# A change to a kernel

A Trainium2 kernel in raw Bass for eight cores. Each change is traced through the code before it is run; then its result is given, and at the end why.

## The inputs

From the reference program:

~~~python
kernel_name = 'mk_seq_postln_d1_jaxref_1024_ce3937'
def setup_inputs(seed: int = 0):
    np.random.seed(seed)
    _w = jnp.asarray
    def _L0_attn_setup():
        import jax, jax.numpy as jnp
        import numpy as np
        HEADS = 16
        NUM_CHUNKS = 8
        key = jax.random.key(seed)
        ks = jax.random.split(key, 6)
        B, T, C = (4, 4096, 1024)
        s = 1.0 / np.sqrt(C)
        x = jax.random.normal(ks[0], (B, T, C), jnp.float32)
        Wqkv = jax.random.normal(ks[1], (3 * C, C), jnp.float32) * s
        Wout = jax.random.normal(ks[2], (C, C), jnp.float32) * s
        bout = jnp.zeros((C,), jnp.float32)
        Wl1 = jax.random.normal(ks[3], (64, 1), jnp.float32)
        bl1 = jnp.zeros((64,), jnp.float32)
        Wl2 = jax.random.normal(ks[4], (HEADS, 64), jnp.float32) * 0.125
        bl2 = jnp.zeros((HEADS,), jnp.float32)
        return dict(x=x, Wqkv=Wqkv, Wout=Wout, bout=bout, Wl1=Wl1, bl1=bl1, Wl2=Wl2, bl2=bl2)
    _L0_attn_in = _L0_attn_setup()
    def _L0_ffn_setup():
        import jax, jax.numpy as jnp
        import numpy as np
        E = 8
        key = jax.random.key(seed)
        k0, k1, k2, k3 = jax.random.split(key, 4)
        B, S, H, F = (4, 4096, 1024, 4096)
        x = jax.random.normal(k0, (B, S, H), jnp.float32)
        Wr = jax.random.normal(k1, (E, H), jnp.float32) * 0.02
        W1 = jax.random.normal(k2, (E, H, F), jnp.float32) * 0.02
        b1 = jnp.zeros((E, F), jnp.float32)
        W2 = jax.random.normal(k3, (E, F, H), jnp.float32) * 0.02
        b2 = jnp.zeros((E, H), jnp.float32)
        return {'x': x, 'Wr': Wr, 'W1': W1, 'b1': b1, 'W2': W2, 'b2': b2}
    _L0_ffn_in = _L0_ffn_setup()
    _d = {
        "L0_attn_x": _L0_attn_in["x"],
        "L0_attn_Wqkv": _L0_attn_in["Wqkv"],
        "L0_attn_Wout": _L0_attn_in["Wout"],
        "L0_attn_bout": _L0_attn_in["bout"],
        "L0_attn_Wl1": _L0_attn_in["Wl1"],
        "L0_attn_bl1": _L0_attn_in["bl1"],
        "L0_attn_Wl2": _L0_attn_in["Wl2"],
        "L0_attn_bl2": _L0_attn_in["bl2"],
        "L0_ffn_Wr": _L0_ffn_in["Wr"],
        "L0_ffn_W1": _L0_ffn_in["W1"],
        "L0_ffn_b1": _L0_ffn_in["b1"],
        "L0_ffn_W2": _L0_ffn_in["W2"],
        "L0_ffn_b2": _L0_ffn_in["b2"],
    }
    _x0 = _d["L0_attn_x"]
    _d["L0_attn_x"] = jax.random.normal(jax.random.fold_in(jax.random.key(seed), 1), (8, 2048, 1024), dtype=_x0.dtype)
    del _x0
    return _d
~~~

## The kernel

This version passes the check below.

~~~python
import numpy as np
import ml_dtypes
import concourse.bass as bass
import concourse.mybir as mybir
from concourse.bass_utils import run_bass_kernel_spmd
F32 = mybir.dt.float32
BF16 = mybir.dt.bfloat16
I32 = mybir.dt.int32
AF = mybir.ActivationFunctionType
ALU = mybir.AluOpType
AX = mybir.AxisListType
T = 2048
C = 1024
H = 16
FF = 4096
NE = 8
EPS = 1e-5
MAGIC = 0x5F1FFFF9
K1 = 0.703952253
K2 = 2.38924456
NP = 32
NU = 64
NT = 16
HS = 70
SEM_NAMES = (
    "cst", "lc", "c_id", "bout_in", "b2_in", "pos", "iota", "logpos", "h1", "small",
    "lam_mm", "lam", "lam0", "lsplit", "c_sel",
    "tr_mm", "tr_out", "b6_mm", "b6_out", "b7_mm", "b7_out", "sc_mm", "av_mm", "av_out",
    "mx", "ex", "rc", "psc", "xb", "bn", "mv", "lnv", "rs", "nw", "nrm", "nrmb",
    "h_mm", "gelu", "y_mm", "z2", "rt_mm", "rt_sb", "rtt_mm", "rsm", "rex", "p7", "nmr",
    "x1id", "xb2", "bn2", "mv2", "lnv2", "rs2", "nrm2",
) + tuple(f"wq{j}" for j in range(8)) + tuple(f"wk{j}" for j in range(8)) \
  + tuple(f"wv{n}" for n in range(4)) + tuple(f"wo{n}" for n in range(4)) \
  + tuple(f"xt{b}{n}" for b in range(2) for n in range(4)) \
  + tuple(f"lam_in{i}" for i in range(4)) \
  + tuple(f"xr_in{i}" for i in range(6)) + tuple(f"z_st{i}" for i in range(6)) \
  + tuple(f"w1img{i}" for i in range(4)) + tuple(f"w2img{i}" for i in range(8)) \
  + tuple(f"w1_in{i}" for i in range(4)) + tuple(f"w2_in{i}" for i in range(8)) \
  + tuple(f"x1_in{i}" for i in range(2)) + tuple(f"out{i}" for i in range(4))
WO_HS = [23 + 2 * w for w in range(16)] + [57, 59, 61, 63, 64, 65, 66, 67]
WO_BY_HS = {i: w for w, i in enumerate(WO_HS)}
LN1_HS = [WO_HS[2 * t + 1] + 1 for t in range(12)]
LN1_BY_HS = {i: t for t, i in enumerate(LN1_HS)}
Z1_STEP = {(i + 1) // 2: t for t, i in enumerate(LN1_HS[:11])}
X1_BY_HS = {i + 2: t for t, i in enumerate(LN1_HS[:11])}
SLOT = [(t + 2) % 6 for t in range(NT)]
TURN = [SLOT[:t].count(SLOT[t]) for t in range(NT)]
def x_chunk_at(i):
    s, r = divmod(i - 2, 16)
    return (s + 1, r // 2) if 1 <= s <= 2 and r in (0, 2, 4, 6) else None
TR_USERS = []
B6_USERS = []
B7_USERS = []
for i in range(HS):
    g, odd = divmod(i, 2)
    if i >= 6:
        TR_USERS.append(("t", i - 6))
    if not odd:
        if g < NP:
            B6_USERS.append(("q", g))
            B7_USERS += [("l", g), ("k", g)]
    else:
        if g == 0:
            B6_USERS.append(("v", 0))
        if g + 1 < NP:
            B6_USERS.append(("v", g + 1))
    if i in WO_BY_HS:
        B7_USERS.append(("wo", WO_BY_HS[i]))
    if i in X1_BY_HS:
        TR_USERS.append(("x1", X1_BY_HS[i]))
B7_USERS += [("wo", w) for w in range(24, 32)]
TR_USERS += [("x1", t) for t in range(11, 16)]
TR_AT = {b: n + 1 for n, b in enumerate(TR_USERS)}
B6_AT = {b: n + 1 for n, b in enumerate(B6_USERS)}
B7_AT = {b: n + 1 for n, b in enumerate(B7_USERS)}
def build_nc():
    nc = bass.Bass("TRN2", target_bir_lowering=False, dynamic_dma_scratch_size=16384)
    x_d = nc.dram_tensor("x", [T, C], F32, kind="ExternalInput")
    xt_d = nc.dram_tensor("xt", [4, 128, 4096], F32, kind="ExternalInput")
    wqk_d = nc.dram_tensor("wqk", [16, 128, 1024], F32, kind="ExternalInput")
    wv_d = nc.dram_tensor("wv", [4, 128, 2048], F32, kind="ExternalInput")
    wo_d = nc.dram_tensor("wo", [4, 128, 2048], F32, kind="ExternalInput")
    bout_d = nc.dram_tensor("bout", [C], F32, kind="ExternalInput")
    cst_d = nc.dram_tensor("cst", [128, 160], F32, kind="ExternalInput")
    lc_d = nc.dram_tensor("lc", [128, 88], F32, kind="ExternalInput")
    w1_d = nc.dram_tensor("w1", [C, FF], F32, kind="ExternalInput")
    w2_d = nc.dram_tensor("w2", [FF, C], F32, kind="ExternalInput")
    b2_d = nc.dram_tensor("b2", [C], F32, kind="ExternalInput")
    out_d = nc.dram_tensor("out", [T, C], F32, kind="ExternalOutput")
    w1img_d = nc.dram_tensor("w1img", [128, 32768], BF16, kind="Internal")
    w2img_d = nc.dram_tensor("w2img", [128, 32768], BF16, kind="Internal")
    z1_d = nc.dram_tensor("z1d", [T, C], F32, kind="Internal")
    sel_np = np.zeros((64, 8, 2, 64), dtype=ml_dtypes.bfloat16)
    for j in range(48):
        sel_np[j, (j % 16) // 2, j % 2, :] = 1.0
    sel_d = nc.inline_tensor(sel_np.reshape(64, 1024), name="csel")
    ident_bf_d = nc.inline_tensor(np.eye(128, dtype=ml_dtypes.bfloat16), name="cidbf")
    A = nc.alloc_sbuf_tensor
    at = nc.alloc_sbuf_tensor_at
    identbf = A("identbf", [128, 128], BF16)
    cst = A("cst_sb", [128, 160], F32)
    wrT = A("wrT", [128, 64], BF16)
    mv = A("mv", [128, 32], F32)
    rstd = A("rstd", [128, 16], F32)
    nmr = A("nmr", [128, 16], F32)
    p7 = A("p7", [128, 16], F32)
    bns = A("bns", [128, 24], F32)
    mv2 = A("mv2", [128, 4], F32)
    rs2 = A("rs2", [128, 2], F32)
    lnt = A("lnt", [128, 4], F32)
    posb = A("posb", [128, 8], F32)
    nm = A("nm", [128, 8], F32)
    sm = A("sm", [128, 8], F32)
    rr = A("rr", [128, 8], F32)
    rst = A("rst", [128, 48], F32)
    lsc = A("lsc", [128, 512], F32)
    x1T = A("x1T", [128, 16384], BF16)
    w1f = A("w1f", [128, 8192], BF16)
    wqkvT = A("wqkvT", [128, 24576], BF16)
    hT = A("hT", [128, 16384], BF16)
    w2sb = A("w2sb", [128, 32768], BF16)
    bbc = A("bbc", [128, 1024], F32)
    xres = A("xres", [128, 2048], F32)
    a_x1T = nc.lookup_mloc(x1T).addr
    a_w1f = nc.lookup_mloc(w1f).addr
    a_wq = nc.lookup_mloc(wqkvT).addr
    a_h = nc.lookup_mloc(hT).addr
    a_w2 = nc.lookup_mloc(w2sb).addr
    w1r = at("w1r", [128, 24576], BF16, offset=a_wq)
    xT = at("xT", [128, 8192], BF16, offset=a_h)
    qT = at("qT", [128, 2048], BF16, offset=a_h + 16384)
    kT = at("kT", [128, 2048], BF16, offset=a_h + 20480)
    vtok = at("vtok", [128, 4096], BF16, offset=a_h + 24576)
    pex = at("pex", [128, 4096], BF16, offset=a_w2)
    pts = at("pts", [128, 2048], BF16, offset=a_w2 + 8192)
    lams = at("lams", [128, 1024], F32, offset=a_w2 + 12288)
    lamq = at("lamq", [64, 2048], BF16, offset=a_w2 + 20480)
    sel = at("sel", [64, 1024], BF16, offset=a_w2 + 24576)
    x1bf = at("x1bf", [128, 2048], BF16, offset=a_w2 + 28672)
    woT = at("woT", [128, 8192], BF16, offset=a_w2 + 32768)
    aoT = at("aoT", [128, 8192], BF16, offset=a_w2 + 49152)
    xring = at("xring", [128, 4096], F32, offset=a_w1f)
    h1 = at("h1", [64, 2048], F32, offset=a_x1T)
    lamrow = at("lamrow", [16, 2048], F32, offset=a_x1T + 8192)
    iota = at("iota_sb", [64, 512], F32, offset=a_x1T + 16384)
    lc = at("lc_sb", [128, 88], F32, offset=a_x1T + 18432)
    lhi = at("lhi", [16, 2048], BF16, offset=a_x1T + 20480)
    lmid = at("lmid", [16, 2048], BF16, offset=a_x1T + 24576)
    llo = at("llo", [16, 2048], BF16, offset=a_x1T + 28672)
    wl1col, bl1col, bl2col = lc[0:64, 16:17], lc[0:64, 17:18], lc[0:16, 18:19]
    identf = cst[:, 32:160]
    sc_ps = nc.alloc_psum_tensor("sc_ps", [128, 2048], F32)
    tr_ps = nc.alloc_psum_tensor("tr_ps", [128, 1024], BF16)
    av_ps = nc.alloc_psum_tensor("av_ps", [128, 512], F32)
    b6_ps = nc.alloc_psum_tensor("b6_ps", [128, 512], F32)
    b7_ps = nc.alloc_psum_tensor("b7_ps", [128, 512], F32)
    y_ps = (tr_ps[:, :].bitcast(F32), av_ps[:, :], b6_ps[:, :], b7_ps[:, :])
    sem = {s: nc.alloc_semaphore(name=s) for s in SEM_NAMES}
    def ap(t, row, np_, p0, c0, *dims):
        return bass.AP(t, p0 * row + c0, [[row, np_], *[list(d) for d in dims]])
    def xa(t, jh=None):
        buf, o = (xring, SLOT[t] * 1024) if SLOT[t] < 4 else (xres, (SLOT[t] - 4) * 1024)
        if jh is None:
            return buf[:, o:o + 1024]
        return buf[:, o + jh * 512:o + jh * 512 + 512]
    def xf(t, jh=None):
        o = (t % 2) * 1024
        if jh is None:
            return xres[:, o:o + 1024]
        return xres[:, o + jh * 512:o + jh * 512 + 512]
    def rows(d, t):
        return bass.AP(d, t * 128 * 1024, [[1024, 128], [1, 1024]])
    def w1_at(f, cc):
        fb, f8 = divmod(f, 8)
        if fb == 3:
            return w1f[:, cc * 1024 + f8 * 128:cc * 1024 + f8 * 128 + 128]
        o = fb * 8192 + cc * 1024 + f8 * 128
        return w1r[:, o:o + 128]
    W2_PLACE = (0, 1, 2, 4, 5, 6, 7, 3)
    def w2_at(f, jh):
        o = W2_PLACE[f // 4] * 4096 + (f % 4) * 1024 + jh * 512
        return w2sb[:, o:o + 512]
    def sync_program(e):
        e.dma_start(cst[:, :], cst_d.ap()).then_inc(sem["cst"], 16)
        e.dma_start(identbf[:, :], ident_bf_d.ap()).then_inc(sem["c_id"], 16)
        e.dma_start(sel[:, :], sel_d.ap()).then_inc(sem["c_sel"], 16)
        e.wait_ge(sem["lam0"], 1)
        for s in range(4):
            e.wait_ge(sem["lsplit"], 4 * s + 4)
            for n, part in enumerate((lhi, lmid, llo)):
                e.dma_start(ap(lamq, 2048, 16, 16 * n, s * 512, (1, 512)),
                            ap(part, 2048, 16, 0, s * 512, (1, 512))).then_inc(sem[f"lam_in{s}"], 16)
        e.dma_start(bbc[:, :], bass.AP(bout_d, 0, [[0, 128], [1, 1024]])).then_inc(sem["bout_in"], 16)
        for step in range(36):
            if 5 <= step < 11:
                e.wait_ge(sem["b7_out"], B7_AT[("k", step)])
                xa_load(e, step - 5)
            if step in Z1_STEP:
                z1_store(e, Z1_STEP[step])
            if step - 3 in Z1_STEP and Z1_STEP[step - 3] + 6 < NT:
                xa_load(e, Z1_STEP[step - 3] + 6)
            if step == 31:
                e.wait_ge(sem["b6_mm"], B6_AT[("v", 31)])
                e.wait_ge(sem["b7_mm"], B7_AT[("k", 31)])
                for fb in range(3):
                    e.wait_ge(sem[f"w1img{fb}"], 128)
                    e.dma_start(w1r[:, fb * 8192:fb * 8192 + 8192],
                                bass.AP(w1img_d, fb * 8192, [[32768, 128], [1, 8192]])).then_inc(sem[f"w1_in{fb}"], 16)
        for t in range(11, 14):
            z1_store(e, t)
        e.wait_ge(sem["nrmb"], 2)
        for t in range(10, 14):
            e.wait_ge(sem[f"z_st{SLOT[t]}"], 16 * (TURN[t] + 1))
        e.wait_ge(sem["w1img3"], 128)
        e.dma_start(w1f[:, :], bass.AP(w1img_d, 3 * 8192, [[32768, 128], [1, 8192]])).then_inc(sem["w1_in3"], 16)
        z1_store(e, 14)
        e.wait_ge(sem["b7_mm"], B7_AT[("wo", 31)])
        for n in range(3, 7):
            w2_load(e, n)
        z1_store(e, 15)
        e.wait_ge(sem["xb"], 16)
        e.dma_start(bbc[:, :], bass.AP(b2_d, 0, [[0, 128], [1, 1024]])).then_inc(sem["b2_in"], 16)
        e.wait_ge(sem["tr_mm"], TR_AT[("x1", 15)])
        w2_load(e, 7)
        for t in range(2):
            e.wait_ge(sem["nrmb"], 3 + t)
            e.wait_ge(sem[f"z_st{SLOT[14 + t]}"], 16 * (TURN[14 + t] + 1))
            e.dma_start(xf(t), rows(z1_d, t)).then_inc(sem[f"x1_in{t}"], 16)
        for t in range(NT):
            for jh in range(2):
                e.wait_ge(sem["nrm2"], 2 * t + jh + 1)
                e.dma_start(bass.AP(out_d, t * 128 * 1024 + jh * 512, [[1024, 128], [1, 512]]),
                            xf(t, jh)).then_inc(sem[f"out{2 * (t % 2) + jh}"], 16)
            if t + 2 < NT:
                e.wait_ge(sem[f"out{2 * (t % 2)}"], 16 * (t // 2 + 1))
                e.wait_ge(sem[f"out{2 * (t % 2) + 1}"], 16 * (t // 2 + 1))
                e.dma_start(xf(t), rows(z1_d, t + 2)).then_inc(sem[f"x1_in{t % 2}"], 16)
        for n in range(4):
            e.wait_ge(sem[f"out{n}"], 128)
        e.nop()
    def z1_store(e, t):
        e.wait_ge(sem["b7_out"], B7_AT[("wo", 2 * t + 1)])
        e.dma_start(rows(z1_d, t), xa(t)).then_inc(sem[f"z_st{SLOT[t]}"], 16)
    def xa_load(e, t):
        if t >= 6:
            e.wait_ge(sem["nrm"], t - 5)
            e.wait_ge(sem[f"z_st{SLOT[t]}"], 16 * TURN[t])
        e.dma_start(xa(t), rows(x_d, t)).then_inc(sem[f"xr_in{SLOT[t]}"], 16)
    def w2_load(e, n):
        e.wait_ge(sem[f"w2img{n}"], 64)
        e.dma_start(w2sb[:, W2_PLACE[n] * 4096:W2_PLACE[n] * 4096 + 4096],
                    bass.AP(w2img_d, n * 4096, [[32768, 128], [1, 4096]])).then_inc(sem[f"w2_in{n}"], 16)
    def xt_load(e, s, n):
        o = (s % 2) * 4096 + n * 1024
        e.dma_start(xT[:, o:o + 1024], bass.AP(xt_d, s * 128 * 4096 + n * 1024, [[4096, 128], [1, 1024]])).then_inc(
            sem[f"xt{s % 2}{n}"], 16)
    def wq_load(e, j):
        e.dma_start(wqkvT[:, j * 1024:j * 1024 + 1024], bass.AP(wqk_d, j * 128 * 1024, [[1024, 128], [1, 1024]])).then_inc(
            sem[f"wq{j}"], 16)
    def wk_load(e, j):
        e.dma_start(wqkvT[:, (8 + j) * 1024:(8 + j) * 1024 + 1024],
                    bass.AP(wqk_d, (8 + j) * 128 * 1024, [[1024, 128], [1, 1024]])).then_inc(sem[f"wk{j}"], 16)
    def wv_load(e, n):
        e.dma_start(wqkvT[:, 16384 + n * 2048:16384 + n * 2048 + 2048],
                    bass.AP(wv_d, n * 128 * 2048, [[2048, 128], [1, 2048]])).then_inc(sem[f"wv{n}"], 16)
    def wo_load(e, n):
        e.dma_start(woT[:, n * 2048:n * 2048 + 2048],
                    bass.AP(wo_d, n * 128 * 2048, [[2048, 128], [1, 2048]])).then_inc(sem[f"wo{n}"], 16)
    def gpsimd_program(e):
        wq_load(e, 0)
        e.iota(iota[:, :], [[1, 512]], base=0, channel_multiplier=0,
               allow_small_or_imprecise_dtypes=True).then_inc(sem["iota"], 1)
        for n in range(4):
            xt_load(e, 0, n)
        wk_load(e, 0)
        wv_load(e, 0)
        wq_load(e, 1)
        wk_load(e, 1)
        wv_load(e, 1)
        for j in range(2, 4):
            wq_load(e, j)
            wk_load(e, j)
        wv_load(e, 2)
        wv_load(e, 3)
        for j in range(4, 8):
            wq_load(e, j)
            wk_load(e, j)
        for n in range(4):
            xt_load(e, 1, n)
        for n in range(4):
            wo_load(e, n)
        for i in range(HS):
            g, odd = divmod(i, 2)
            u = i - 4
            if x_chunk_at(i) is not None:
                s, n = x_chunk_at(i)
                if n == 0:
                    e.wait_ge(sem["b6_mm"], B6_AT[("q", 8 * (s - 2) + 7)])
                    e.wait_ge(sem["b7_mm"], B7_AT[("k", 8 * (s - 2) + 7)])
                xt_load(e, s, n)
            if i in LN1_BY_HS:
                nmr_1(e, LN1_BY_HS[i])
            if 14 <= i < 66:
                image_dma(e, i - 14)
            if 0 <= u < NU:
                e.wait_ge(sem["rc"], u + 1)
                for j in range(4):
                    q = pex[:, (u % 4) * 1024 + j * 256:(u % 4) * 1024 + j * 256 + 256]
                    k = e.tensor_scalar(q, q, rr[:, (u % 2) * 4 + j:(u % 2) * 4 + j + 1], 1.0, ALU.mult, ALU.mult)
                k.then_inc(sem["psc"], 1)
            if i >= 17 and i % 4 == 1:
                add_bout(e, (i - 17) // 4)
        for t in range(14, 16):
            add_bout(e, t)
        e.wait_ge(sem["b7_out"], B7_AT[("k", 31)])
        e.wait_ge(sem["tr_mm"], TR_AT[("t", 63)])
        e.wait_ge(sem["av_mm"], 32)
        for f in range(12):
            e.dma_start(w2sb[:, f * 1024:f * 1024 + 1024],
                        bass.AP(w2_d, f * 128 * C, [[C, 128], [1, 1024]])).then_inc(sem[f"w2_in{f // 4}"], 16)
        for t in range(12, 16):
            nmr_1(e, t)
    def nmr_1(e, t):
        if t < 12:
            e.wait_ge(sem["rs"], t + 1)
        else:
            e.wait_ge(sem["nw"], 9 * (t - 11))
        e.tensor_scalar(nmr[:, t:t + 1], mv[:, 2 * t:2 * t + 1], rstd[:, t:t + 1], -1.0, ALU.mult, ALU.mult).then_inc(sem["nmr"], 1)
    def image_dma(e, n):
        if n < 32:
            fb, cc = divmod(n, 8)
            e.dma_start(bass.AP(w1img_d, fb * 8192 + cc * 1024, [[32768, 128], [1, 1024]]),
                        bass.AP(w1_d, cc * 128 * FF + fb * 1024, [[FF, 128], [1, 1024]])).then_inc(sem[f"w1img{fb}"], 16)
        else:
            f = n - 20
            e.dma_start(bass.AP(w2img_d, f * 1024, [[32768, 128], [1, 1024]]),
                        bass.AP(w2_d, f * 128 * C, [[C, 128], [1, 1024]])).then_inc(sem[f"w2img{f // 4}"], 16)
    def add_bout(e, t):
        if t == 0:
            e.wait_ge(sem["bout_in"], 16)
        e.wait_ge(sem[f"xr_in{SLOT[t]}"], 16 * (TURN[t] + 1))
        e.tensor_tensor(xa(t), xa(t), bbc[:, :], ALU.add).then_inc(sem["xb"], 1)
    def tensor_program(e):
        def mm(out, lhsT, rhs, start, stop):
            return e.matmul(out, lhsT, rhs, start=start, stop=stop, skip_group_check=True)
        def tr_bank(unit):
            if TR_AT[unit] > 1:
                e.wait_ge(sem["tr_out"], TR_AT[unit] - 1)
        def b6_bank(unit):
            if B6_AT[unit] > 1:
                e.wait_ge(sem["b6_out"], B6_AT[unit] - 1)
        def b7_bank(unit):
            if B7_AT[unit] > 1:
                e.wait_ge(sem["b7_out"], B7_AT[unit] - 1)
        def eight(dst, src):
            for cc in range(8):
                i = e.transpose(dst[:, cc * 128:cc * 128 + 128], src(cc), identbf[:, :])
            return i
        def x1_transpose(t):
            tr_bank(("x1", t))
            if t < 12:
                e.wait_ge(sem["nrm"], t + 1)
            else:
                e.wait_ge(sem["nrmb"], t - 11)
            o = (t % 2) * 1024
            eight(tr_ps, lambda cc: x1bf[:, o + cc * 128:o + cc * 128 + 128]).then_inc(sem["tr_mm"], 1)
        def xt_ready(s, n):
            e.wait_ge(sem[f"xt{s % 2}{n}"], 16 * (s // 2 + 1))
        def xT_at(s, cc, c0, n):
            o = (s % 2) * 4096 + cc * 512 + c0
            return xT[:, o:o + n]
        def q_unit(g):
            s, p = divmod(g, 8)
            b6_bank(("q", g))
            if s == 0:
                e.wait_ge(sem[f"wq{p}"], 16)
            for cc in range(8):
                if p == 0 and cc % 2 == 0:
                    xt_ready(s, cc // 2)
                i = mm(b6_ps[:, :], wqkvT[:, p * 1024 + cc * 128:p * 1024 + cc * 128 + 128], xT_at(s, cc, 0, 512), cc == 0, cc == 7)
            i.then_inc(sem["b6_mm"], 1)
        def k_unit(g):
            s, p = divmod(g, 8)
            b7_bank(("k", g))
            if s == 0:
                e.wait_ge(sem[f"wk{p}"], 16)
            for cc in range(8):
                o = (8 + p) * 1024 + cc * 128
                i = mm(b7_ps[:, :], wqkvT[:, o:o + 128], xT_at(s, cc, 0, 512), cc == 0, cc == 7)
            i.then_inc(sem["b7_mm"], 1)
        def v_unit(m):
            s, r = divmod(m, 8)
            hv, tt = divmod(r, 4)
            b6_bank(("v", m))
            if m < 4:
                a, half = divmod(m, 2)
                e.wait_ge(sem[f"wv{a}"], 16)
                for t2 in range(2):
                    for cc in range(8):
                        o = 16384 + a * 2048 + cc * 256
                        i = mm(b6_ps[:, t2 * 256:t2 * 256 + 256], xT_at(0, cc, (2 * half + t2) * 128, 128),
                               wqkvT[:, o:o + 256], cc == 0, cc == 7)
            else:
                for cc in range(8):
                    if s and r == 0 and cc % 2 == 0:
                        xt_ready(s, cc // 2)
                    if m == 4 and cc % 4 == 0:
                        e.wait_ge(sem[f"wv{2 + cc // 4}"], 16)
                    wv = ap(wqkvT, 24576, 128, 0, 16384 + cc * 256, (2048, 2), (1, 256)) if hv == 0 else \
                        wqkvT[:, 20480 + cc * 512:20480 + cc * 512 + 512]
                    i = mm(b6_ps[:, :], xT_at(s, cc, tt * 128, 128), wv, cc == 0, cc == 7)
            i.then_inc(sem["b6_mm"], 1)
        def wo_unit(w):
            s, r = divmod(w, 8)
            tt, jh = divmod(r, 2)
            b7_bank(("wo", w))
            if r == 0:
                e.wait_ge(sem["av_out"], 8 * s + 8)
            for cc in range(8):
                if w < 2 and cc % 4 == 0:
                    e.wait_ge(sem[f"wo{2 * jh + cc // 4}"], 16)
                o = (s % 2) * 4096 + cc * 512 + tt * 128
                i = mm(b7_ps[:, :], aoT[:, o:o + 128], woT[:, jh * 4096 + cc * 512:jh * 4096 + cc * 512 + 512], cc == 0, cc == 7)
            i.then_inc(sem["b7_mm"], 1)
        def score_pair(g):
            e.wait_ge(sem["b6_out"], B6_AT[("q", g)])
            e.wait_ge(sem["b7_out"], B7_AT[("k", g)])
            if g:
                e.wait_ge(sem["ex"], 2 * g)
            else:
                e.wait_ge(sem["lam"], 4)
            for c in range(2):
                o = (g % 4) * 512 + c * 256
                for qb in range(2):
                    for hh in range(2):
                        i = mm(sc_ps[:, c * 1024 + hh * 512 + qb * 256:c * 1024 + hh * 512 + qb * 256 + 256],
                               ap(qT, 2048, 64, 64 * hh, o + qb * 128, (1, 128)),
                               ap(kT, 2048, 64, 64 * hh, o, (1, 256)), True, True)
                i.then_inc(sem["sc_mm"], 1)
        def p_transpose(u):
            tr_bank(("t", u))
            e.wait_ge(sem["psc"], u + 1)
            if u == 0:
                e.wait_ge(sem["c_id"], 16)
            for hh in range(2):
                for kb in range(2):
                    for qb in range(2):
                        o = (u % 4) * 1024 + (hh * 2 + qb) * 256 + kb * 128
                        d = (hh * 2 + kb) * 256 + qb * 128
                        i = e.transpose(tr_ps[:, d:d + 128], pex[:, o:o + 128], identbf[:, :])
            i.then_inc(sem["tr_mm"], 1)
        def av_pair(g):
            n = g // 4
            e.wait_ge(sem["tr_out"], TR_AT[("t", 2 * g + 1)])
            if g:
                e.wait_ge(sem["av_out"], g)
            e.wait_ge(sem["b6_out"], B6_AT[("v", 4 * n + 3 if n else 2 * (g // 2) + 1)])
            for c in range(2):
                for kb in range(2):
                    for hh in range(2):
                        o = (n % 2) * 2048 + (2 * c + kb) * 512 + (g % 4) * 128 + hh * 64
                        i = mm(ap(av_ps, 512, 64, 64 * hh, c * 256, (1, 256)), vtok[:, o:o + 64],
                               pts[:, c * 1024 + (hh * 2 + kb) * 256:c * 1024 + (hh * 2 + kb) * 256 + 256],
                               kb == 0, kb == 1)
            i.then_inc(sem["av_mm"], 1)
        def h_unit(gi, f):
            n = 32 * gi + f
            if n < 4:
                e.wait_ge(sem["ex"], 63 + n // 2)
            else:
                e.wait_ge(sem["gelu"], n - 3)
            if gi == 0 and f % 8 == 0:
                e.wait_ge(sem[f"w1_in{f // 8}"], 16)
            if f == 0:
                e.wait_ge(sem["tr_out"], TR_AT[("x1", 4 * gi + 3)])
            for cc in range(8):
                o = gi * 4096 + cc * 512
                i = mm(sc_ps[:, (n % 4) * 512:(n % 4) * 512 + 512], w1_at(f, cc), x1T[:, o:o + 512], cc == 0, cc == 7)
            i.then_inc(sem["h_mm"], 1)
        def y_unit(gi, tt, jh):
            n = 8 * gi + 2 * tt + jh
            if n >= 4:
                e.wait_ge(sem["z2"], n - 3)
            elif n == 2:
                e.wait_ge(sem["rsm"], 2)
            for f in range(32):
                if n < 2 and f % 4 == 0:
                    e.wait_ge(sem[f"w2_in{f // 4}"], 64 if f < 12 else 16)
                if tt == 0 and jh == 0:
                    e.wait_ge(sem["gelu"], 32 * gi + f + 1)
                i = mm(y_ps[n % 4], hT[:, f * 512 + tt * 128:f * 512 + tt * 128 + 128], w2_at(f, jh), f == 0, f == 31)
                if n == 0 and f == 15:
                    router_back()
            i.then_inc(sem["y_mm"], 1)
        def router_scores():
            e.wait_ge(sem["tr_out"], TR_AT[("x1", 15)])
            e.wait_ge(sem["b7_out"], B7_AT[("wo", 31)])
            e.wait_ge(sem["small"], 1)
            for cc in range(8):
                for s in range(4):
                    i = mm(ap(b7_ps, 512, 8, 32 * s, 0, (1, 512)), wrT[:, cc * 8:cc * 8 + 8],
                           x1T[:, s * 4096 + cc * 512:s * 4096 + cc * 512 + 512], cc == 0, cc == 7)
            i.then_inc(sem["rt_mm"], 1)
        def router_back():
            e.wait_ge(sem["rt_sb"], 1)
            e.wait_ge(sem["cst"], 16)
            for tt in range(4):
                i = e.transpose(b6_ps[:, tt * 128:tt * 128 + 128], lsc[:, tt * 128:tt * 128 + 128], identf)
            i.then_inc(sem["rtt_mm"], 1)
        def lam_unit(s):
            e.wait_ge(sem["h1"], s + 1)
            i = mm(ap(sc_ps, 2048, 16, 0, s * 512, (1, 512)), lc[0:64, 0:16], h1[:, s * 512:s * 512 + 512], True, True)
            i.then_inc(sem["lam_mm"], 1)
        def lam_rows(g):
            s, p = divmod(g, 8)
            b7_bank(("l", g))
            if g == 0:
                e.wait_ge(sem["c_sel"], 16)
            if p == 0:
                e.wait_ge(sem[f"lam_in{s}"], 48)
            mm(b7_ps[:, :], sel[:, p * 128:p * 128 + 128], lamq[:, s * 512:s * 512 + 512], True, True).then_inc(sem["b7_mm"], 1)
        e.wait_ge(sem["lc"], 16)
        e.wait_ge(sem["h1"], 1)
        lam_unit(0)
        for i in range(HS):
            g, odd = divmod(i, 2)
            u = i - 4
            if 0 <= u < NU and not odd:
                score_pair(u // 2)
            if not odd and 0 < g < NP:
                lam_rows(g)
            if not odd and g < NP:
                q_unit(g)
            if odd:
                if g == 0:
                    v_unit(0)
                if g + 1 < NP:
                    v_unit(g + 1)
            if 0 <= u - 2 < NU:
                p_transpose(u - 2)
            if not odd:
                if g == 0:
                    lam_unit(1)
                    lam_unit(2)
                    lam_unit(3)
                    lam_rows(0)
                if g < NP:
                    k_unit(g)
            if i in WO_BY_HS:
                wo_unit(WO_BY_HS[i])
            if 0 <= u - 2 < NU and (u - 2) % 2:
                av_pair((u - 2) // 2)
            if i in X1_BY_HS:
                x1_transpose(X1_BY_HS[i])
            if i == 67:
                h_unit(0, 0)
            if i == 68:
                h_unit(0, 1)
                h_unit(0, 2)
            if i == 69:
                h_unit(0, 3)
        for f in range(4, 32):
            h_unit(0, f)
            if f < 20 and f % 2:
                wo_unit(24 + (f - 4) // 2)
            if f in (6, 12, 16, 20, 23):
                x1_transpose({6: 11, 12: 12, 16: 13, 20: 14, 23: 15}[f])
            if f == 29:
                router_scores()
        for gi in range(4):
            if gi:
                for f in range(32):
                    h_unit(gi, f)
            for tt in range(4):
                for jh in range(2):
                    y_unit(gi, tt, jh)
    def scalar_program(e):
        e.dma_start(lc[:, :], lc_d.ap()).then_inc(sem["lc"], 16)
        e.wait_ge(sem["pos"], 2)
        e.wait_ge(sem["iota"], 1)
        e.activation(h1[:, 0:512], iota[:, :], AF.Ln, bias=posb[0:64, 0:1], scale=1.0).then_inc(sem["logpos"], 1)
        e.wait_ge(sem["lc"], 16)
        e.wait_ge(sem["logpos"], 1)
        e.activation(h1[:, 0:512], h1[:, 0:512], AF.Relu, bias=bl1col, scale=wl1col).then_inc(sem["h1"], 1)
        for s in range(1, 4):
            e.activation(h1[:, s * 512:s * 512 + 512], iota[:, :], AF.Ln, bias=posb[0:64, s:s + 1], scale=1.0).then_inc(sem["logpos"], 1)
        e.wait_ge(sem["logpos"], 4)
        for s in range(1, 4):
            e.activation(h1[:, s * 512:s * 512 + 512], h1[:, s * 512:s * 512 + 512], AF.Relu,
                         bias=bl1col, scale=wl1col).then_inc(sem["h1"], 1)
        for s in range(4):
            e.wait_ge(sem["lam_mm"], s + 1)
            e.activation(lamrow[:, s * 512:s * 512 + 512], ap(sc_ps, 2048, 16, 0, s * 512, (1, 512)), AF.Sigmoid,
                         bias=bl2col, scale=1.0).then_inc(sem["lam"], 1)
            if s == 0:
                q_out(e, 0)
        lam_out(e, 0)
        for i in range(HS):
            g, odd = divmod(i, 2)
            u = i - 4
            if i in LN1_BY_HS:
                rstd_rows(e, LN1_BY_HS[i])
            if not odd and 0 < g < NP:
                lam_out(e, g)
            if 0 <= u < NU:
                e.wait_ge(sem["mx"], u + 1)
                if u >= 4:
                    e.wait_ge(sem["tr_mm"], TR_AT[("t", u - 4)])
                if u >= 2:
                    e.wait_ge(sem["rc"], u - 1)
                exp_part(e, u, 0)
                exp_part(e, u, 1)
            if odd and 0 <= u < NU:
                exp_part(e, u, 2)
                exp_part(e, u, 3).then_inc(sem["ex"], 1)
            if not odd and 0 < g < NP:
                q_out(e, g)
            if odd:
                if g == 0:
                    v_out(e, 0)
                if g + 1 < NP:
                    v_out(e, g + 1)
            if not odd and 0 <= u < NU:
                exp_part(e, u, 2)
                exp_part(e, u, 3).then_inc(sem["ex"], 1)
            if 0 <= u - 2 < NU and (u - 2) % 2:
                av_out(e, (u - 2) // 2)
            if i in LN1_BY_HS:
                ln1_act(e, LN1_BY_HS[i])
            if i == 68:
                gelu(e, 0)
                gelu(e, 1)
            if i == 69:
                gelu(e, 2)
                gelu(e, 3)
        for gi in range(4):
            for f in range(4 if gi == 0 else 0, 32):
                gelu(e, 32 * gi + f)
            if gi == 0:
                e.wait_ge(sem["rsm"], 2)
                e.activation(lsc[:, 0:128], lsc[:, 0:128], AF.Exp).then_inc(sem["rex"], 1)
                e.wait_ge(sem["nmr"], 16)
            x1_rows(e, 4 * gi)
            x1_rows(e, 4 * gi + 1)
            for tt in range(4):
                if gi == 3:
                    rstd_out(e, 12 + tt)
                if tt < 2:
                    x1_rows(e, 4 * gi + tt + 2)
    def rstd_rows(e, t):
        e.wait_ge(sem["mv"], t + 1)
        e.activation(lnt[:, 2:3], mv[:, 2 * t + 1:2 * t + 2], AF.Ln, bias=posb[:, 4:5], scale=1.0).then_inc(sem["lnv"], 1)
        e.wait_ge(sem["lnv"], t + 1)
        e.activation(rstd[:, t:t + 1], lnt[:, 2:3], AF.Exp, scale=-0.5).then_inc(sem["rs"], 1)
    def ln1_act(e, t):
        e.wait_ge(sem["nmr"], t + 1)
        if t >= 2:
            e.wait_ge(sem["tr_mm"], TR_AT[("x1", t - 2)])
        e.activation(x1bf[:, (t % 2) * 1024:(t % 2) * 1024 + 1024], xa(t), AF.Identity, bias=nmr[:, t:t + 1],
                     scale=rstd[:, t:t + 1]).then_inc(sem["nrm"], 1)
    def rstd_out(e, t):
        e.wait_ge(sem["mv2"], t + 1)
        e.activation(lnt[:, 2:3], mv2[:, (t % 2) * 2 + 1:(t % 2) * 2 + 2], AF.Ln, bias=posb[:, 4:5], scale=1.0).then_inc(sem["lnv2"], 1)
        e.wait_ge(sem["lnv2"], t - 11)
        e.activation(rs2[:, t % 2:t % 2 + 1], lnt[:, 2:3], AF.Exp, scale=-0.5).then_inc(sem["rs2"], 1)
    def gelu(e, n):
        gi, f = divmod(n, 32)
        e.wait_ge(sem["h_mm"], n + 1)
        if gi and f == 0:
            e.wait_ge(sem["y_mm"], 8 * gi)
        if n == 0:
            e.wait_ge(sem["sc_mm"], 64)
            e.wait_ge(sem["cst"], 16)
        if n == 24:
            e.wait_ge(sem["av_mm"], 32)
        e.activation(hT[:, f * 512:f * 512 + 512], sc_ps[:, (n % 4) * 512:(n % 4) * 512 + 512], AF.Gelu,
                     bias=cst[:, f:f + 1], scale=1.0).then_inc(sem["gelu"], 1)
    def exp_part(e, u, j):
        b = (u % 2) * 4 + j
        return e.activation(pex[:, (u % 4) * 1024 + j * 256:(u % 4) * 1024 + j * 256 + 256],
                            sc_ps[:, (u % 2) * 1024 + j * 256:(u % 2) * 1024 + j * 256 + 256], AF.Exp,
                            bias=nm[:, b:b + 1], scale=1.0, accum_out=sm[:, b:b + 1])
    def lam_out(e, g):
        e.wait_ge(sem["b7_mm"], B7_AT[("l", g)])
        if g >= 2:
            e.wait_ge(sem["b7_out"], B7_AT[("k", g - 2)])
        e.copy(lams[:, (g % 2) * 512:(g % 2) * 512 + 512], b7_ps[:, :]).then_inc(sem["b7_out"], 1)
    def q_out(e, g):
        e.wait_ge(sem["b6_mm"], B6_AT[("q", g)])
        if g >= 4:
            e.wait_ge(sem["sc_mm"], 2 * (g - 4) + 2)
        e.mul(qT[:, (g % 4) * 512:(g % 4) * 512 + 512], b6_ps[:, :], 0.125).then_inc(sem["b6_out"], 1)
    def v_out(e, m):
        n, tt = divmod(m, 4)
        e.wait_ge(sem["b6_mm"], B6_AT[("v", m)])
        if n >= 2 and tt == 0:
            e.wait_ge(sem["av_mm"], 4 * (n - 2) + 4)
        if m < 4:
            a, half = divmod(m, 2)
            e.copy(ap(vtok, 4096, 128, 0, half * 1024 + a * 256, (512, 2), (1, 256)),
                   ap(b6_ps, 512, 128, 0, 0, (256, 2), (1, 256))).then_inc(sem["b6_out"], 1)
        else:
            o = (n % 2) * 2048 + tt * 512
            e.copy(vtok[:, o:o + 512], b6_ps[:, :]).then_inc(sem["b6_out"], 1)
    def av_out(e, g):
        s, p = divmod(g, 8)
        e.wait_ge(sem["av_mm"], g + 1)
        if s >= 2 and p == 0:
            e.wait_ge(sem["b7_mm"], B7_AT[("wo", 8 * (s - 2) + 7)])
        o = (s % 2) * 4096 + p * 512
        e.copy(aoT[:, o:o + 512], av_ps[:, :]).then_inc(sem["av_out"], 1)
    def x1_rows(e, t):
        e.wait_ge(sem[f"x1_in{t % 2}"], 16 * (t // 2 + 1))
        e.activation(xf(t), xf(t), AF.Identity, bias=nmr[:, t:t + 1], scale=rstd[:, t:t + 1]).then_inc(sem["x1id"], 1)
    def vector_program(e):
        for s in range(4):
            k = e.memset(posb[:, s:s + 1], 512.0 * s + 1.0)
        k.then_inc(sem["pos"], 1)
        e.memset(posb[:, 4:5], EPS)
        e.memset(lsc[:, :], 0.0).then_inc(sem["pos"], 1)
        e.memset(lamq[:, :], 0.0).then_inc(sem["lam0"], 1)
        e.wait_ge(sem["lc"], 16)
        e.tensor_copy(wrT[:, :], lc[:, 24:88]).then_inc(sem["small"], 1)
        lam_split(e, 0)
        for i in range(HS):
            g, odd = divmod(i, 2)
            u = i - 4
            if 0 <= u < NU and not odd:
                row_max(e, u)
                row_max(e, u + 1)
            if 0 <= u - 2 < NU:
                v = u - 2
                e.wait_ge(sem["tr_mm"], TR_AT[("t", v)])
                if v >= 2:
                    e.wait_ge(sem["av_mm"], v // 2)
                e.tensor_copy(pts[:, (v % 2) * 1024:(v % 2) * 1024 + 1024], tr_ps[:, :]).then_inc(sem["tr_out"], 1)
            if not odd:
                if g < NP:
                    k_out(e, g)
                if g == 0:
                    for s in range(1, 4):
                        lam_split(e, s)
            if i in WO_BY_HS:
                z1_half(e, WO_BY_HS[i])
            if 0 <= u < NU:
                e.wait_ge(sem["ex"], u + 1)
                if u >= 2:
                    e.wait_ge(sem["psc"], u - 1)
                e.reciprocal(rr[:, (u % 2) * 4:(u % 2) * 4 + 4], sm[:, (u % 2) * 4:(u % 2) * 4 + 4]).then_inc(sem["rc"], 1)
            if i in WO_BY_HS:
                z1_stats(e, WO_BY_HS[i])
            if i in X1_BY_HS:
                x1_out(e, X1_BY_HS[i])
        for w in range(24, 32):
            z1_half(e, w)
            z1_stats(e, w)
            if w == 24:
                x1_out(e, 11)
            if w % 2:
                ln1_rows(e, w // 2)
            if w % 2 and w > 25:
                x1_out(e, w // 2 - 1)
        x1_out(e, 15)
        router_out(e)
        for t in range(NT):
            ln2_tile(e, t)
    def row_max(e, u):
        e.wait_ge(sem["sc_mm"], u + 1)
        e.tensor_reduce(nm[:, (u % 2) * 4:(u % 2) * 4 + 4],
                        ap(sc_ps, 2048, 128, 0, (u % 2) * 1024, (256, 4), (1, 256)),
                        AX.X, ALU.max, negate=True).then_inc(sem["mx"], 1)
    def eight_of(t):
        return t[:, :].rearrange("p (a b) -> p a b", a=8)
    def lam_split(e, s):
        o = s * 512
        row, hi, mid, lo = (t[:, o:o + 512] for t in (lamrow, lhi, lmid, llo))
        e.wait_ge(sem["lam"], s + 1)
        e.tensor_copy(hi, row).then_inc(sem["lsplit"], 1)
        e.wait_ge(sem["lsplit"], 4 * s + 1)
        e.tensor_tensor(row, row, hi, ALU.subtract).then_inc(sem["lsplit"], 1)
        e.wait_ge(sem["lsplit"], 4 * s + 2)
        e.tensor_copy(mid, row).then_inc(sem["lsplit"], 1)
        e.wait_ge(sem["lsplit"], 4 * s + 3)
        e.tensor_tensor(lo, row, mid, ALU.subtract).then_inc(sem["lsplit"], 1)
    def k_out(e, g):
        e.wait_ge(sem["b7_mm"], B7_AT[("k", g)])
        e.wait_ge(sem["b7_out"], B7_AT[("l", g)])
        if g >= 4:
            e.wait_ge(sem["sc_mm"], 2 * (g - 4) + 2)
        e.tensor_tensor(kT[:, (g % 4) * 512:(g % 4) * 512 + 512], b7_ps[:, :], lams[:, (g % 2) * 512:(g % 2) * 512 + 512],
                        ALU.mult).then_inc(sem["b7_out"], 1)
    def z1_half(e, w):
        t, jh = divmod(w, 2)
        e.wait_ge(sem["b7_mm"], B7_AT[("wo", w)])
        e.wait_ge(sem["xb"], t + 1)
        e.tensor_tensor(xa(t, jh), b7_ps[:, :], xa(t, jh), ALU.add).then_inc(sem["b7_out"], 1)
    def z1_stats(e, w):
        t, jh = divmod(w, 2)
        e.wait_ge(sem["b7_out"], B7_AT[("wo", w)])
        if t:
            e.wait_ge(sem["mv"], t)
        e.bn_stats(bns[:, jh * 6:jh * 6 + 6], xa(t, jh)).then_inc(sem["bn"], 1)
        if jh:
            e.wait_ge(sem["bn"], w + 1)
            e.bn_aggr(mv[:, 2 * t:2 * t + 2], bns[:, 0:12]).then_inc(sem["mv"], 1)
    def rsqrt(e, n0, var, y):
        v, t = lnt[:, 0:1], lnt[:, 1:2]
        e.tensor_scalar(v, var, EPS, None, ALU.add).then_inc(sem["nw"], 1)
        e.wait_ge(sem["nw"], n0 + 1)
        e.tensor_scalar(t.bitcast(I32), v.bitcast(I32), 1, None, ALU.logical_shift_right).then_inc(sem["nw"], 1)
        e.wait_ge(sem["nw"], n0 + 2)
        e.tensor_scalar(y.bitcast(I32), t.bitcast(I32), -1.0, float(MAGIC), ALU.mult, ALU.add).then_inc(sem["nw"], 1)
        for r, (a, b) in enumerate(((-K1, K1 * K2), (-0.5, 1.5))):
            e.wait_ge(sem["nw"], n0 + 3 * r + 3)
            e.scalar_tensor_tensor(t, v, y, y, ALU.mult, ALU.mult).then_inc(sem["nw"], 1)
            e.wait_ge(sem["nw"], n0 + 3 * r + 4)
            e.tensor_scalar(t, t, a, b, ALU.mult, ALU.add).then_inc(sem["nw"], 1)
            e.wait_ge(sem["nw"], n0 + 3 * r + 5)
            e.tensor_tensor(y, y, t, ALU.mult).then_inc(sem["nw"], 1)
    def ln1_rows(e, t):
        e.wait_ge(sem["mv"], t + 1)
        rsqrt(e, 9 * (t - 12), mv[:, 2 * t + 1:2 * t + 2], rstd[:, t:t + 1])
        e.wait_ge(sem["nw"], 9 * (t - 12) + 9)
        e.wait_ge(sem["tr_mm"], TR_AT[("x1", t - 2)])
        e.tensor_scalar(x1bf[:, (t % 2) * 1024:(t % 2) * 1024 + 1024], xa(t), mv[:, 2 * t:2 * t + 1], rstd[:, t:t + 1],
                        ALU.subtract, ALU.mult).then_inc(sem["nrmb"], 1)
    def x1_out(e, t):
        s, tt = divmod(t, 4)
        e.wait_ge(sem["tr_mm"], TR_AT[("x1", t)])
        e.tensor_copy(ap(x1T, 16384, 128, 0, s * 4096 + tt * 128, (512, 8), (1, 128)), eight_of(tr_ps)).then_inc(sem["tr_out"], 1)
    def router_out(e):
        e.wait_ge(sem["rt_mm"], 1)
        e.tensor_copy(lsc[:, :], b7_ps[:, :]).then_inc(sem["rt_sb"], 1)
        e.wait_ge(sem["rtt_mm"], 1)
        logits = ap(b6_ps, 512, 128, 0, 0, (128, 4), (32, 4), (1, 8))
        m, s, r = rst[:, 0:16], rst[:, 16:32], rst[:, 32:48]
        ex = lsc[:, 0:128].rearrange("p (a b c) -> p a b c", a=4, b=4)
        e.tensor_reduce(m, logits, AX.X, ALU.max).then_inc(sem["rsm"], 1)
        e.wait_ge(sem["rsm"], 1)
        e.tensor_tensor(ex, logits, ap(rst, 48, 128, 0, 0, (4, 4), (1, 4), (0, 8)), ALU.subtract).then_inc(sem["rsm"], 1)
        e.wait_ge(sem["rex"], 1)
        e.tensor_reduce(s, ex, AX.X, ALU.add).then_inc(sem["rsm"], 1)
        e.wait_ge(sem["rsm"], 3)
        e.reciprocal(r, s).then_inc(sem["rsm"], 1)
        e.wait_ge(sem["rsm"], 4)
        e.tensor_tensor(p7[:, :], r, ap(lsc, 512, 128, 0, 7, (8, 16)), ALU.mult).then_inc(sem["p7"], 1)
    def ln2_tile(e, t):
        gi, tt = divmod(t, 4)
        p = p7[:, tt * 4 + gi:tt * 4 + gi + 1]
        if t == 0:
            e.wait_ge(sem["b2_in"], 16)
            e.wait_ge(sem["p7"], 1)
        e.wait_ge(sem["x1id"], t + 1)
        e.scalar_tensor_tensor(xf(t), bbc[:, :], p, xf(t), ALU.mult, ALU.add).then_inc(sem["xb2"], 1)
        e.wait_ge(sem["xb2"], t + 1)
        for jh in range(2):
            e.wait_ge(sem["y_mm"], 2 * t + jh + 1)
            e.scalar_tensor_tensor(xf(t, jh), y_ps[(2 * t + jh) % 4], p, xf(t, jh), ALU.mult, ALU.add).then_inc(sem["z2"], 1)
            e.wait_ge(sem["z2"], 2 * t + jh + 1)
            if t:
                e.wait_ge(sem["mv2"], t)
            e.bn_stats(bns[:, 12 + jh * 6:18 + jh * 6], xf(t, jh)).then_inc(sem["bn2"], 1)
        m = mv2[:, (t % 2) * 2:(t % 2) * 2 + 2]
        r = rs2[:, t % 2:t % 2 + 1]
        e.wait_ge(sem["bn2"], 2 * t + 2)
        e.bn_aggr(m, bns[:, 12:24]).then_inc(sem["mv2"], 1)
        e.wait_ge(sem["mv2"], t + 1)
        if t < 12:
            rsqrt(e, 36 + 9 * t, m[:, 1:2], r)
            e.wait_ge(sem["nw"], 36 + 9 * t + 9)
        else:
            e.wait_ge(sem["rs2"], t - 11)
        for jh in range(2):
            e.tensor_scalar(xf(t, jh), xf(t, jh), m[:, 0:1], r, ALU.subtract, ALU.mult).then_inc(sem["nrm2"], 1)
    with nc.Block() as block, nc.allow_low_precision(
            reason="bf16 matmul operands by design; fp32 accumulation stays in PSUM"):
        @block.tensor
        def _(eng):
            tensor_program(eng)
        @block.vector
        def _(eng):
            vector_program(eng)
        @block.scalar
        def _(eng):
            scalar_program(eng)
        @block.gpsimd
        def _(eng):
            gpsimd_program(eng)
        @block.sync
        def _(eng):
            sync_program(eng)
    return nc
_NC_CACHE = None
def kernel(L0_attn_x, L0_attn_Wqkv, L0_attn_Wout, L0_attn_bout, L0_attn_Wl1,
           L0_attn_bl1, L0_attn_Wl2, L0_attn_bl2, L0_ffn_Wr, L0_ffn_W1, L0_ffn_b1,
           L0_ffn_W2, L0_ffn_b2):
    nc = build_nc()
    x = np.ascontiguousarray(np.asarray(L0_attn_x, dtype=np.float32))
    wqkv = np.asarray(L0_attn_Wqkv, np.float32)
    wout = np.asarray(L0_attn_Wout, np.float32)
    wr = np.asarray(L0_ffn_Wr, np.float32)
    bl2 = np.asarray(L0_attn_bl2, np.float32)
    wl2 = np.asarray(L0_attn_Wl2, np.float32)
    cst = np.concatenate([np.asarray(L0_ffn_b1, np.float32)[NE - 1].reshape(32, 128).T,
                          np.eye(128, dtype=np.float32)], axis=1)
    lc = np.zeros((128, 88), np.float32)
    lc[0:64, 0:16] = wl2.T
    lc[0:64, 16] = np.asarray(L0_attn_Wl1, np.float32)[:, 0]
    lc[0:64, 17] = np.asarray(L0_attn_bl1, np.float32)
    lc[0:16, 18] = bl2
    lc[:, 24:88] = wr.reshape(NE, 8, 128).transpose(2, 1, 0).reshape(128, 64)
    common = {
        "wqk": np.ascontiguousarray(wqkv[:2 * C].reshape(16, 128, 8, 128).transpose(0, 3, 2, 1).reshape(16, 128, 1024)),
        "wv": np.ascontiguousarray(np.concatenate([
            wqkv[2 * C:2 * C + 512].reshape(2, 256, 8, 128).transpose(0, 3, 2, 1).reshape(2, 128, 2048),
            wqkv[2 * C + 512:].reshape(512, 2, 4, 128).transpose(1, 3, 2, 0).reshape(2, 128, 2048)], axis=0)),
        "wo": np.ascontiguousarray(wout.reshape(2, 512, 2, 4, 128).transpose(0, 2, 4, 3, 1).reshape(4, 128, 2048)),
        "bout": np.ascontiguousarray(np.asarray(L0_attn_bout, np.float32)),
        "cst": np.ascontiguousarray(cst),
        "lc": lc,
        "w1": np.ascontiguousarray(np.asarray(L0_ffn_W1, np.float32)[NE - 1]),
        "w2": np.ascontiguousarray(np.asarray(L0_ffn_W2, np.float32)[NE - 1]),
        "b2": np.ascontiguousarray(np.asarray(L0_ffn_b2, np.float32)[NE - 1]),
    }
    in_maps = [dict(common, x=np.ascontiguousarray(x[b]),
                    xt=np.ascontiguousarray(x[b].reshape(4, 512, 8, 128).transpose(0, 3, 2, 1).reshape(4, 128, 4096)))
               for b in range(8)]
    res = run_bass_kernel_spmd(nc, in_maps, core_ids=list(range(8)))
    out = np.stack([np.asarray(res.results[b]["out"], dtype=np.float32)
                    for b in range(8)], axis=0)
    return out
~~~

## The check

Each version is built for the chip and then run in the instruction-level simulator with its race detector on. The run must end, and the outputs must be finite and agree with the reference within bounds. A version can fail by a data race, a semaphore race, a deadlock, NaN or inf, wrong values, a read of memory that it has not written, or a refusal by the build. The simulator fills memory that was never written with NaN and refuses most reads of bytes that still belong to an earlier tile. The race detector takes semaphore waits and drains, with what follows from them, as order. Queue order serves between TensorE's matmuls and transposes, except in the row-tile case below; on another engine it does not order a compute instruction's write after an earlier compute instruction's read, whatever the distance. It also counts as data races, when nothing orders them, two engines on one PSUM bank and 32-partition quadrant, reads included; two matmuls from different row tiles of one tiling mode into one bank and quadrant; and two Pool instructions in which different Q7 cores both read or both write the same 16 partitions, the cores being counted from each operand's start partition. A wait on an engine's compute instruction covers its earlier compute instructions. Most reads of SBUF or PSUM bytes last written under another tensor's name are refused, padding included.

## Change 1, to the kernel above

~~~diff
--- before.py
+++ after.py
@@ -28,7 +28,7 @@
     "tr_mm", "tr_out", "b6_mm", "b6_out", "b7_mm", "b7_out", "sc_mm", "av_mm", "av_out",
     "mx", "ex", "rc", "psc", "xb", "bn", "mv", "lnv", "rs", "nw", "nrm", "nrmb",
     "h_mm", "gelu", "y_mm", "z2", "rt_mm", "rt_sb", "rtt_mm", "rsm", "rex", "p7", "nmr",
-    "x1id", "xb2", "bn2", "mv2", "lnv2", "rs2", "nrm2",
+    "x1t0", "x1t1", "x1id", "xb2", "bn2", "mv2", "lnv2", "rs2", "nrm2",
 ) + tuple(f"wq{j}" for j in range(8)) + tuple(f"wk{j}" for j in range(8)) \
   + tuple(f"wv{n}" for n in range(4)) + tuple(f"wo{n}" for n in range(4)) \
   + tuple(f"xt{b}{n}" for b in range(2) for n in range(4)) \
@@ -42,7 +42,9 @@
 LN1_HS = [WO_HS[2 * t + 1] + 1 for t in range(12)]
 LN1_BY_HS = {i: t for t, i in enumerate(LN1_HS)}
 Z1_STEP = {(i + 1) // 2: t for t, i in enumerate(LN1_HS[:11])}
-X1_BY_HS = {i + 2: t for t, i in enumerate(LN1_HS[:11])}
+X1_DMA = 9
+X1_STEP = {(i + 1) // 2 + 1: t for t, i in enumerate(LN1_HS[:X1_DMA])}
+X1_BY_HS = {LN1_HS[t] + 2: t for t in range(X1_DMA, 11)}
 SLOT = [(t + 2) % 6 for t in range(NT)]
 TURN = [SLOT[:t].count(SLOT[t]) for t in range(NT)]
 def x_chunk_at(i):
@@ -197,6 +199,8 @@
                 xa_load(e, step - 5)
             if step in Z1_STEP:
                 z1_store(e, Z1_STEP[step])
+            if step in X1_STEP:
+                x1_dma(e, X1_STEP[step])
             if step - 3 in Z1_STEP and Z1_STEP[step - 3] + 6 < NT:
                 xa_load(e, Z1_STEP[step - 3] + 6)
             if step == 31:
@@ -238,6 +242,11 @@
         for n in range(4):
             e.wait_ge(sem[f"out{n}"], 128)
         e.nop()
+    def x1_dma(e, t):
+        s, tt = divmod(t, 4)
+        e.wait_ge(sem["nrm"], t + 1)
+        e.dma_start_transpose(ap(x1T, 16384, 128, 0, s * 4096 + tt * 128, (512, 8), (1, 128)),
+                              x1bf[:, (t % 2) * 1024:(t % 2) * 1024 + 1024]).then_inc(sem[f"x1t{t % 2}"], 16)
     def z1_store(e, t):
         e.wait_ge(sem["b7_out"], B7_AT[("wo", 2 * t + 1)])
         e.dma_start(rows(z1_d, t), xa(t)).then_inc(sem[f"z_st{SLOT[t]}"], 16)
@@ -472,7 +481,11 @@
             if gi == 0 and f % 8 == 0:
                 e.wait_ge(sem[f"w1_in{f // 8}"], 16)
             if f == 0:
-                e.wait_ge(sem["tr_out"], TR_AT[("x1", 4 * gi + 3)])
+                if gi == 0:
+                    e.wait_ge(sem["x1t0"], 16 * ((X1_DMA + 1) // 2))
+                    e.wait_ge(sem["x1t1"], 16 * (X1_DMA // 2))
+                if gi >= 2:
+                    e.wait_ge(sem["tr_out"], TR_AT[("x1", 4 * gi + 3)])
             for cc in range(8):
                 o = gi * 4096 + cc * 512
                 i = mm(sc_ps[:, (n % 4) * 512:(n % 4) * 512 + 512], w1_at(f, cc), x1T[:, o:o + 512], cc == 0, cc == 7)
@@ -654,7 +667,9 @@
         e.activation(rstd[:, t:t + 1], lnt[:, 2:3], AF.Exp, scale=-0.5).then_inc(sem["rs"], 1)
     def ln1_act(e, t):
         e.wait_ge(sem["nmr"], t + 1)
-        if t >= 2:
+        if 2 <= t < X1_DMA + 2:
+            e.wait_ge(sem[f"x1t{t % 2}"], 16 * (t // 2))
+        elif t >= 2:
             e.wait_ge(sem["tr_mm"], TR_AT[("x1", t - 2)])
         e.activation(x1bf[:, (t % 2) * 1024:(t % 2) * 1024 + 1024], xa(t), AF.Identity, bias=nmr[:, t:t + 1],
                      scale=rstd[:, t:t + 1]).then_inc(sem["nrm"], 1)
~~~

### Trace

**Step 1, the hunks.**
- `SEM_NAMES`: two new semaphores, `x1t0` and `x1t1`.
- Tables: `X1_DMA = 9`; `X1_STEP` is new; `X1_BY_HS` keeps only t = 9 and 10. `TR_USERS` and `TR_AT` shrink with it.
- `sync_program`: `x1_dma` after the z1 store of a step.
- `x1_dma`: DMA transpose from `x1bf` half t%2 into `x1T`, +16 on `x1t{t%2}`.
- `h_unit`: gi 0 waits on `x1t0`/`x1t1`, gi 1 on nothing, gi 2 and 3 on `tr_out` as before.
- `ln1_act`: t = 2..10 waits on `x1t`, t = 11 on `tr_mm`.

**Step 2, the tables.** `WO_HS` is 23,25,..,53, then 57,59,61,63,64,65,66,67. `LN1_HS` is therefore 26,30,34,38,42,46,50,54,60,64,66,68. `X1_STEP` is 14,16,..,28 for t = 0..7, and (61)//2+1 = 31 for t = 8, so no keys collide. `X1_BY_HS` is {66: 9, 68: 10}. `TR_USERS` then ends t60, x1 9, t61, t62, x1 10, t63, x1 11..15. PE calls `p_transpose` before `x1_transpose` in one half step, and VectorE copies `pts` before `x1_out`; both follow that order. Every tile 0..15 has exactly one transposer: 0..8 by DMA, 9 and 10 in the loop, 11..15 in the tail.

**Step 3, semaphore counts.** `x1t0` gets t = 0,2,4,6,8, which is 80; `x1t1` gets t = 1,3,5,7, which is 64. `h_unit` waits for 16*((9+1)//2) = 80 and 16*(9//2) = 64, the full totals. `ln1_act(2)` waits `x1t0` ≥ 16 (t = 0), `ln1_act(3)` `x1t1` ≥ 16, `ln1_act(9)` 64 (t = 7), `ln1_act(10)` 80 (t = 8). Could two DMAs on one semaphore be in flight, so that partial increments mix? The Trainium skill's DMA page warns that one in-flight DMA's early completions can fill another's count. Here `x1_dma(t+2)` waits `nrm` ≥ t+3, and `ln1_act(t+2)`, which gives that value, has already waited for `x1_dma(t)` in full. No overlap on either semaphore. The name list totals 136 semaphores, below the 256 on the core, of which some are reserved.

**Step 4, does `x1bf` stay ordered?** The read by `x1_dma(t)` follows `e.wait_ge(sem["nrm"], t + 1)`. The next write of that half is `ln1_act(t+2)`, gated by the full count. Half 1 after t = 7: `ln1_act(9)` waits 64; PE `x1_transpose(9)` waits `nrm` ≥ 10; `ln1_act(11)` waits `tr_mm` of x1 9. Half 0: `ln1_act(10)` waits 80, then `ln1_rows(12)` waits `tr_mm` of x1 10. `w2_load(e, 7)` overwrites `x1bf` only after `tr_mm` of x1 15, which follows all of these.

**Step 5, what lies under the new `x1T` writes?** Bytes of `x1T`: s = 0 covers `h1`; s = 1 `lamrow`; s = 2 `iota`, `lc`, `lhi`; s = 3 `lmid`, `llo`. Tiles 0..3 go over `h1`: its last reader is `lam_unit(3)` on PE at i = 0, whose `lam_mm` ACT waits on long before `nrm` 1. Tiles 4..7 go over `lamrow`: VectorE's `lam_split` reads it, and the `lsplit` increments and later `mx`/`rc` traffic reach ACT before `nrm` 5. Tile 8 writes 16384 + cc*1024 + [0,256): `iota`, part of `lc`, and `lhi`.

Is the `lhi` read by the `lamq` DMAs finished, given that the same queue does not order this transpose after them? PE's `lam_rows(24)` waits `lam_in3` ≥ 48 at i = 48 and the earlier ones at 0, 16 and 32. ACT's `lam_out(24)` waits on that PE work, and `ln1_act(8)` comes at i = 60, before `nrm` 9. The path exists. `wrT`'s read of `lc` is an early VectorE instruction, ahead of any `mx`; `iota` is read by ACT itself and its Pool write was waited on.

**Step 6, readers of `x1T`.** gi 0 reads tiles 0..3 and gi 1 reads 4..7, all landed at `h_unit(0, 0)`'s two full counts, so gi 1 needs no further wait on the same queue. gi 2 reads 8 (same counts) and 9..11 with `tr_out` of x1 11. gi 3 waits x1 15. `router_scores` reads all after `h_unit(0, 0)` and its own `tr_out` wait for x1 15. All bytes are written under the name `x1T`. The dropped gi 0 `tr_out` wait guarded nothing else: the `sc_ps` banks have `ex`, and `y_ps[0]`, in the `tr_ps` bank, is reached after `router_scores`' wait.

**Step 7, can the sync queue lock?** `x1_dma(0)` at step 14 waits ACT at i = 26. That needs wo 0 and 1 and `xa(0)`, loaded at step 5. In general `ln1_act(t)` needs `x1_dma(t-2)` at step 10+2t. Before it stand `z1_store(t-2)` and `xa_load(t+3)`, which wait `nrm` t-2 and stores already issued. For t = 10, step 31 is preceded by `z1_store(8)` and `xa_load(13)` (`nrm` 8). The three w1 loads at step 31 come after `x1_dma(8)`, which needs i = 60, while `h_unit(0, 0)` is at i = 67. `xa` loads at 16, 18,.. already waited the same `nrm`. No cycle appears.

**Step 8, is the transpose legal?** The Trainium skill's DMA page asks for HWDGE, an SBUF destination, a 2-byte dtype, a partition count in multiples of 16 and 32-byte alignment. SP issues it; both tensors are bf16; there are 128 partitions; offsets are multiples of 256 bytes (`x1bf` half: 2048). Dim 0 of the destination steps one row of 16384. Only one stream transposes, so the two-stream corruption does not arise, and nothing sends remote writes. Input [128, 1024] against output [128, 8, 128] gives out[p, cc, r] = in[r, cc*128 + p], the layout `x1_out` produced, if the builder blocks the columns by 128. The Trainium skill does not say how the call maps a 3-D output; this is the one thing the printed lines do not settle.

**Step 9, forecast.** Ordering, counts and coverage all close. The riskiest new access is `x1_dma(8)` writing over `lhi`, closed by `e.wait_ge(sem["nrm"], t + 1)` through PE's `lam_in3` wait. What remains is the builder's acceptance and block order of the SBUF-to-SBUF transpose: H if refused, F if blocked otherwise. A pass is expected.

Verdict before the run: it passes the check (chance of passing: 77 in 100).

### Result

The version passed the check. It also gave the right result on a Trainium2 chip.

## Why change 1 passed

A near version failed with a semaphore race:

~~~text
SemaphoreRace: Activation (I-7132) waits for semaphore $147 x1t >= 16, which can be met by SP (I-8431) (incremented it to 16) and also by SP (I-8435) (incremented it to 32): on hardware the wait may pass after either.
~~~

From that version to this one:

~~~diff
--- before.py
+++ after.py
@@ -29,5 +29,5 @@
     "mx", "ex", "rc", "psc", "xb", "bn", "mv", "lnv", "rs", "nw", "nrm", "nrmb",
     "h_mm", "gelu", "y_mm", "z2", "rt_mm", "rt_sb", "rtt_mm", "rsm", "rex", "p7", "nmr",
-    "x1t", "x1id", "xb2", "bn2", "mv2", "lnv2", "rs2", "nrm2",
+    "x1t0", "x1t1", "x1id", "xb2", "bn2", "mv2", "lnv2", "rs2", "nrm2",
 ) + tuple(f"wq{j}" for j in range(8)) + tuple(f"wk{j}" for j in range(8)) \
   + tuple(f"wv{n}" for n in range(4)) + tuple(f"wo{n}" for n in range(4)) \
@@ -247,5 +247,5 @@
         e.wait_ge(sem["nrm"], t + 1)
         e.dma_start_transpose(ap(x1T, 16384, 128, 0, s * 4096 + tt * 128, (512, 8), (1, 128)),
-                              x1bf[:, (t % 2) * 1024:(t % 2) * 1024 + 1024]).then_inc(sem["x1t"], 16)
+                              x1bf[:, (t % 2) * 1024:(t % 2) * 1024 + 1024]).then_inc(sem[f"x1t{t % 2}"], 16)
     def z1_store(e, t):
         e.wait_ge(sem["b7_out"], B7_AT[("wo", 2 * t + 1)])
@@ -483,5 +483,6 @@
             if f == 0:
                 if gi == 0:
-                    e.wait_ge(sem["x1t"], 16 * X1_DMA)
+                    e.wait_ge(sem["x1t0"], 16 * ((X1_DMA + 1) // 2))
+                    e.wait_ge(sem["x1t1"], 16 * (X1_DMA // 2))
                 if gi >= 2:
                     e.wait_ge(sem["tr_out"], TR_AT[("x1", 4 * gi + 3)])
@@ -668,5 +669,5 @@
         e.wait_ge(sem["nmr"], t + 1)
         if 2 <= t < X1_DMA + 2:
-            e.wait_ge(sem["x1t"], 16 * (t - 1))
+            e.wait_ge(sem[f"x1t{t % 2}"], 16 * (t // 2))
         elif t >= 2:
             e.wait_ge(sem["tr_mm"], TR_AT[("x1", t - 2)])
~~~

The place where this could most easily break is the completion count of the transposes. `x1_dma(t)` waits only for `nrm` ≥ t+1, so on the sync queue `x1_dma(0)` and `x1_dma(1)` can be in flight together: `ln1_act(1)` waits for no transpose. In the near version both add 16 to `x1t`, and `ln1_act(2)` waits for `x1t` ≥ 16 before it rewrites half 0 of `x1bf`. The message says that I-8431 (to 16) or I-8435 (to 32) can meet that wait; only `x1_dma` adds to `x1t`, 16 a tile in tile order, so these are tiles 0 and 1. The Trainium skill's DMA page gives the rule: two DMAs in flight on one semaphore can fill each other's count, so each in-flight slot needs its own.

Here `.then_inc(sem[f"x1t{t % 2}"], 16)` gives each half of `x1bf` its own semaphore. The next increment of the same one comes from `x1_dma(t+2)`, which waits for `nrm` ≥ t+3. `ln1_act(t+2)` raises `nrm` to that value only after `e.wait_ge(sem[f"x1t{t % 2}"], 16 * (t // 2))` has seen tile t's full count. So each semaphore has one transpose in flight at a time, and every count from 16 up to 80 and 64 has one meaning.

The trace in hindsight. The forecast was right. Step 3 decided it: it asked whether partial increments mix and closed that with the `nrm` chain.

Two statements are false. Step 3: "The name list totals 136 semaphores"; the list holds 134. Step 7: before the transpose stands "`xa_load(t+3)`, which wait `nrm` t-2"; for t = 3..9 `x1_dma(t-2)` precedes that load within the same step, so the last load before it is `xa_load(t+2)`, which waits, if at all, for `nrm` t-3. The absence of a cycle still holds.

Step 8 left open how the builder maps the 3-D output of the transpose; the passing run and the right result on the chip settle it for this call.

To carry over. When a copy moves to DMAs that alternate between two buffer halves, check whether the next DMA can start before the previous one's count is awaited; if it can, and a wait counts only the previous one, each half needs its own semaphore, and that semaphore's next increment must be ordered after the wait or after the increments that the wait counts.
